# A change to a kernel

A Trainium2 kernel in raw Bass. Each change is traced through the code before it is run; then its result is given, and at the end why.

## The inputs

From the reference program:

~~~python
kernel_name = 'mk_cond_seq_d2_seqx_r4_4bc551'
~~~

The reference program's inputs, by name, type and shape:

~~~text
x: float32 [2, 1024, 288]
cond_1152: float32 [2, 288]
L0_cond_W_qkv: float32 [288, 864]
L0_cond_b_qkv: float32 [864]
L0_cond_W_proj: float32 [288, 288]
L0_cond_b_proj: float32 [288]
L0_cond_W_fc1: float32 [288, 1152]
L0_cond_b_fc1: float32 [1152]
L0_cond_W_fc2: float32 [1152, 288]
L0_cond_b_fc2: float32 [288]
L0_cond_W_ada: float32 [288, 1728]
L0_cond_b_ada: float32 [1728]
L1_cond_qkv_w: float32 [288, 864]
L1_cond_qkv_b: float32 [864]
L1_cond_proj_w: float32 [288, 288]
L1_cond_proj_b: float32 [288]
L1_cond_fc1_w: float32 [288, 1152]
L1_cond_fc1_b: float32 [1152]
L1_cond_fc2_w: float32 [1152, 288]
L1_cond_fc2_b: float32 [288]
L1_cond_ada_w: float32 [288, 1728]
L1_cond_ada_b: float32 [1728]
~~~

## The kernel

This version passes the check below. Parts that the changes do not touch are left out, as marked.

~~~python
from contextlib import ExitStack
import concourse.bass as bass
from concourse import mybir
F32 = mybir.dt.float32
F16 = mybir.dt.float16
BF16 = mybir.dt.bfloat16
ALU = mybir.AluOpType
ACT = mybir.ActivationFunctionType
AX = mybir.AxisListType
P = 128
B, L, C = 2, 1024, 288
H, D = 16, 18
FF = 4 * C
NT = B * L // P
TB = L // P
KB = 2
R = C - KB * P
EPS = 1e-6
HS, WS = 16.0, 64.0
UN = 1.0 / (HS * WS)
HG = 4
MROWS = 3 * HG
NPAIR = B * H // 2
BPAIR = H // 2
HROWS = 64
SW = 32
# ... lines 27 to 29 left out
BPARTS = -(-2 * H // PG)
NPART = 2 * BPARTS
KR = 3 * D
MR = 2
# ... lines 34 to 36 left out
RING = 5
# ... lines 38 to 40 left out
VW = 32
NW_QKV, NW_FC1, NW_FC2 = 3 * C, FF, C
def hidden_blocks_kernel(nc, x, cond, qkv_w, qkv_b, proj_w, proj_b, fc1_w, fc1_b, fc2_w, fc2_b,
                         ada_w, ada_b, identity, ones_rows, lo_rows, max_rows, zeros, out):
    gelus = [ACT.Gelu_apprx_tanh, ACT.Gelu]
    with ExitStack() as ctx:
        def sb(name, shape, dt=F32):
            return ctx.enter_context(nc.sbuf_tensor(name, shape, dt))
        def sem(name):
            return ctx.enter_context(nc.semaphore(name))
        x_sb = sb("x_sb", [P, NT, C])
        tokens = sb("tokens", [P, 10240])
        mlp_area = sb("mlp_area", [P, 16384], BF16)
        stack_area = sb("stack_area", [P, RING * 2 * L], F16)
        v_sb = sb("v_sb", [P, NT, H, D])
# ... lines 56 to 58 left out
        w_proj_area = sb("w_proj", [P, 5 * C], F16)
        w_proj = w_proj_area[:].rearrange("p (k n) -> p k n", k=5)
# ... lines 61 to 64 left out
        ada = sb("ada", [P, B, 6, C])
        fc2_bias = sb("fc2_bias", [P, C])
        ident = sb("ident", [P, P])
        ident16 = sb("ident16", [P, P], F16)
        ones_raw = sb("ones_raw", [P, R])
        ones_blk = sb("ones_blk", [P, R], F16)
        lo_row = sb("lo_row", [P, 1])
        power = sb("power", [P, 1])
        eps_pair = sb("eps_pair", [P, 2])
        bn = sb("bn", [P, 2, 6])
        mv = sb("mv", [P, 2, 2])
        mean_var = sb("mean_var", [P, NT, 2])
        rstd = sb("rstd", [P, NT])
        carrier = sb("carrier", [P, 1])
# ... lines 79 to 92 left out
        tail = tokens[:, (5 * B * L + 5 * 2 * C) // 2:]
# ... lines 94 to 105 left out
        hs = [free[:, 4 * C + C * i:5 * C + C * i].bitcast(F16).rearrange("p (s n) -> p s n", s=2)
              for i in range(2)]
        hT = [free[:, 6 * C + 320 * i:6 * C + 320 * (i + 1)].bitcast(F16).rearrange("p (k n) -> p k n", k=5)
              for i in range(2)]
        y_sb = free[:, 3520:3520 + 2 * C].rearrange("p (a n) -> p a n", a=2)
        free2 = mlp_area[:]
        h2T = free2[:, 9216:11776].bitcast(F16).rearrange("p (k n) -> p k n", k=5)
        gs = free2[:, 0:2 * FT * 512].bitcast(F16).rearrange("p (f s n) -> p f s n", f=FT, s=2)
        mlp_hs = [free2[:, 13824 + 2 * C * i:13824 + 2 * C * (i + 1)].bitcast(F16).rearrange("p (s n) -> p s n", s=2)
                  for i in range(4)]
        g_sb = [free2[:, 11776 + 1024 * i:11776 + 1024 * (i + 1)].bitcast(F32) for i in range(2)]
        free_v = v_sb[:].rearrange("p t h d -> p (t h d)")
        ada_cols = free_v[:, 2048:2048 + 2 * C].rearrange("p (r n) -> p r n", r=2)
        free3 = [mlp_area[:].bitcast(F32), tokens[:]]
# ... lines 120 to 125 stand in the diff
        def bank(i):
            return ps[:, i, :]
        HALF = 3 * C // 2
        def bank16(i, dt):
            return ps[:, i, :].bitcast(dt)
# ... lines 131 to 149 left out
        FIRST_BANKS = (4, 5, 6, 7)
        MLP_BANKS = (0, 1, 6, 7)
        HC, NPIECE, NSTEP, MT, KBUF = 32, 4, 16, 7, 3
# ... lines 153 to 169 left out
        proj_low = [w_proj_area[:, 2 * C:4 * C], free_v[:, 4224:4224 + C].bitcast(F16)]
# ... lines 171 to 193 left out
        msa_in = [sem(f"msa_in{b}") for b in range(B)]
        late_in, gate_in = sem("late_in"), sem("gate_in")
        stat_raw, stat_agg, stat_ready, rstd_ready = (sem("stat_raw"), sem("stat_agg"), sem("stat_ready"),
                                                      sem("rstd_ready"))
        xn_done = [sem(f"xn_done{i}") for i in range(3)]
        h_ready = [sem(f"h_ready{i}") for i in range(3)]
        hi_ready = [sem(f"hi_ready{i}") for i in range(3)]
        lo_ready = [sem(f"lo_ready{i}") for i in range(3)]
        turned = [sem(f"turned{i}") for i in range(3)]
        hT_ready = [sem(f"hT_ready{i}") for i in range(3)]
        qkv_mm, qk_ready, v_ready = sem("qkv_mm"), sem("qk_ready"), sem("v_ready")
# ... lines 205 to 209 left out
        max_mm, max_done, neg_done, split_done = (sem("max_mm"), sem("max_done"), sem("neg_done"),
                                                  sem("split_done"))
        parts_ready, max_turned, max_row = sem("parts_ready"), sem("max_turned"), sem("max_row")
# ... lines 213 to 218 stand in the diff
        out_done = sem("out_done")
        CONSTS = 16 * 3
        FULL, MIXED = 1, 6
        def head_rows_job(w, b, i):
            src = []
            for a in range(4):
                first, end = HC * a, HC * (a + 1)
                src.append((slice(first, first + D), w.rearrange("(r a d) n -> a d r n", r=4, a=4)[a][:, 2 * i:2 * i + 2]))
                pad = first + D
# ... lines 228 to 281 left out
        def row_orders(m):
            first, end = 126 * m, min(126 * (m + 1), 3 * C)
# ... lines 284 to 298 left out
        def loaded(l, i):
            if (l, i) in ACT_JOBS[0:QKV_JOBS]:
                return w_first[i], 16 * len(JOBS[l][i][0])
            jobs = (JOBS[0] + JOBS[1])[QKV_JOBS:NJ * l + i + 1]
# ... lines 303 to 308 stand in the diff
        EARLY_BANKS, SIDE_BANKS = (0, 1, 7, 2, 3, 4, 5, 6), (0, 1, 7)
        SCORES_FIRST = -1
        def part_rows(n):
            return min(PROWS, 2 * C - PROWS * (n % BPARTS))
        def part_place(p, x, j):
            u, g = divmod(2 * (2 * (p % BPAIR) + j) + x, PG)
            return BPARTS * (p // BPAIR) + u, D * g
        def parts_used(p):
            return sorted({part_place(p, x, j)[0] for x in range(2) for j in range(2)})
        FIRST_PAIR = [min(p for p in range(NPAIR) if n in parts_used(p)) for n in range(NPART)]
        PAIRS_OF = [[p for p in range(NPAIR) if n in parts_used(p)] for n in range(NPART)]
# ... lines 320 to 337 left out
        def plan_banks():
# ... lines 339 to 341 left out
            at = {b: ALL_SLOTS[0] for b in EARLY_BANKS}
# ... lines 343 to 353 left out
        def freed(step):
# ... lines 355 to 360 left out
            if step[0] == "O":
                return o_ready, step[1] + 1
            if step[0] == "T":
                return hT_ready[0], step[1] + 1
            if step[0] == "V":
                return v_ready, step[1] + 1
            return ada_sum, 2
        def stack_copy(p, x, j, i):
            n, first = part_place(p, x, j)
            low = i == (2 if x else 1)
            to = HROWS * j + D * i
# ... lines 372 to 379 stand in the diff
            return cols[:, :, half, :, e, :]
        def heads_of(dst, x):
            return dst.rearrange("p (h x d) -> p x h d", x=2, d=D)[:, x]
        def columns_of(src, x):
            return src[:, C * x:C * (x + 1)].rearrange("p (h d) -> p h d", d=D)
        block = ctx.enter_context(nc.Block())
        @block.sync
        def _(sp):
# ... lines 388 to 393 left out
            def store_ada(l, r):
                sp.wait_ge(ada_sum, 2 * l + r + 1)
                for g, place in enumerate(ADA_PLACES[r]):
                    sp.dma_start(ada_rows[l, :, place, :], ada_cols[SW * g:SW * g + B, r, :]).then_inc(ada_stored, 16)
                sp.wait_ge(ada_stored, 16 * (6 * l + (6 if r else 2)))
            def spread_ada(l, b, first, end, done):
                sp.dma_start(*spread_of(l, b, first, end)).then_inc(done, 16)
# ... lines 401 to 414 left out
            def load_tokens(q):
                sp.dma_start(x_sb[:, 4 * q:4 * q + 4, :], x_v[:, 4 * q:4 * q + 4, :]).then_inc(x_in[q], 16)
# ... lines 417 to 454 left out
            for b in range(B):
                spread_ada(0, b, 2, 6, late_in)
            store_maxima(0)
            for p in range(NPAIR):
                if p + 2 < NPAIR:
# ... lines 460 to 462 left out
                if p + 1 < NPAIR:
                    store_maxima(p + 1)
            sp.wait_ge(part_mm, QC * NPART)
# ... lines 466 to 472 stand in the diff
            for r in range(2):
                store_ada(1, r)
            sp.wait_ge(h_ready[0], NT)
            sp.wait_ge(proj_y, NT)
            for b in range(B):
                spread_ada(1, b, 0, 3, msa_in[b])
            sp.wait_ge(h_ready[2], NT)
            for b in range(B):
# ... lines 481 to 485 left out
            def fetch_q(i):
# ... lines 487 to 489 left out
                for a in range(4):
                    sp.dma_start(q_rows[i % 2][HC * a:HC * a + D], src[a]).then_inc(q_in[i % 2], 16)
# ... lines 492 to 499 left out
            def fetch_v(i):
# ... lines 501 to 503 left out
                for g in range(4):
                    sp.dma_start(v_rows[HC * g:HC * g + D], src[g]).then_inc(v_in, 16)
# ... lines 506 to 545 left out
        def _(pool):
# ... lines 547 to 563 left out
            def finish_weights(i):
                src = raw(0, i)
                pool.wait_ge(w_scaled, 4 * (i + 1) if i < KB else 4 * KB + 3)
# ... lines 567 to 578 left out
            def invert(t, n):
                pool.wait_ge(stat_ready, n + 1)
                nc.gpsimd.tensor_tensor(rstd[:, bass.ds(t, 1)], mean_var[:, t, 1:2],
                                        power[:], ALU.pow).then_inc(rstd_ready, 1)
            def split_part(n):
# ... lines 584 to 587 left out
                for c in range(QC):
                    cols = slice(512 * c, 512 * (c + 1))
                    pool.wait_ge(part_taken, QC * n + c + 1)
                    nc.gpsimd.tensor_copy(part_hi[n % 2][rows, cols], part_f[rows, cols]).then_inc(part_high, 1)
                    pool.wait_ge(part_high, QC * n + c + 1)
# ... lines 593 to 598 stand in the diff
                parts = max_parts[:].rearrange("p t (j q) -> p q t j", q=MR)
                pool.wait_ge(neg_done, p + 1)
                nc.gpsimd.tensor_scalar(scaled, neg, 1.0 / ONE_ROW, None, ALU.mult).then_inc(split_done, 1)
                if p:
                    pool.wait_ge(max_turned, p)
                pool.wait_ge(split_done, 2 * p + 1)
                nc.gpsimd.tensor_copy(parts[:, 0], scaled).then_inc(split_done, 1)
                pool.wait_ge(split_done, 2 * p + 2)
# ... lines 607 to 614 stand in the diff
                    pool.wait_ge(cell_wide, 2 * k)
                nc.gpsimd.tensor_tensor(cell_scale, cell_inv, pair_mask[:].unsqueeze(1).to_broadcast([P, CELLS, 2]),
                                        ALU.mult).then_inc(scale_ready, 1)
                pool.wait_ge(scale_ready, k + 1)
                e = split_cells(cells[k % 2])
                nc.gpsimd.tensor_tensor(e, e, cell_scale.unsqueeze(2).to_broadcast([P, CELLS, H, 2]), ALU.mult
# ... lines 621 to 633 left out
            def first_rstd(b):
                tiles = slice(TB * b, TB * (b + 1))
                pool.wait_ge(stat_ready, TB * (b + 1))
                nc.gpsimd.tensor_tensor(rstd[:, tiles].unsqueeze(2), mean_var[:, tiles, 1:2],
                                        power[:].unsqueeze(1).to_broadcast([P, TB, 1]), ALU.pow).then_inc(rstd_ready, TB)
# ... lines 639 to 641 left out
            nc.gpsimd.memset(flat[:, :, D + 1:VW], 0.0).then_inc(v_padded, 1)
# ... lines 643 to 646 left out
            for l in range(2):
                if l == 0:
# ... lines 649 to 651 left out
                    pool.wait_ge(ada_mm, 2)
                    for p in range(NPAIR):
                        if p + 2 in FIRST_PAIR:
# ... lines 655 to 669 stand in the diff
                            pool.wait_ge(x_mid, NT + t + 1)
                        for t in OUT_AT.get(k - 2, ()):
                            pool.wait_ge(rstd_ready, 3 * NT + t + 1)
# ... lines 673 to 678 left out
                        for t in OUT_AT.get(k, ()):
                            add_projection(1, t)
                        for t in OUT_AT.get(k - 1, ()):
                            invert(t, 3 * NT + t)
# ... lines 683 to 688 left out
                def add_mlp(t):
                    n = NT * l + t
                    pool.wait_ge(fc2_y, n + 1)
                    nc.gpsimd.tensor_tensor(y_sb[:, t % 2, :], y_sb[:, t % 2, :], ada[:, t // TB, 5, :],
                                            ALU.mult).then_inc(fc2_g, 1)
                    pool.wait_ge(fc2_g, n + 1)
                    nc.gpsimd.tensor_tensor(x_sb[:, t, :], x_sb[:, t, :], y_sb[:, t % 2, :],
                                            ALU.add).then_inc(x_new, 1)
                if l:
                    pool.wait_ge(gate_in, 16 * B)
                add_mlp(0)
                if l == 0:
# ... lines 701 to 704 left out
                    nc.gpsimd.memset(tokens[:, 0:8192], 0.0).then_inc(zeros_set, 1)
# ... lines 706 to 715 left out
        def _(dve):
# ... lines 717 to 728 left out
            def statistics(t, n):
                nc.vector.bn_stats(bn[:, 0, :], x_sb[:, t, :]).then_inc(stat_raw, 1)
                dve.wait_ge(stat_raw, n + 1)
                nc.vector.memset(carrier[:], 0.0)
                nc.vector.bn_aggr(mv[:, 0, :], bn[:, 0, :]).then_inc(stat_agg, 1)
                dve.wait_ge(stat_agg, n + 1)
                nc.vector.tensor_tensor(mean_var[:, t, :], mv[:, 0, :], eps_pair[:], ALU.add
                                        ).then_inc(stat_ready, 1)
            def normalise(ph, t, u, n, k, b, s):
                nc.vector.scalar_tensor_tensor(xn[u], x_sb[:, t, :], mean_var[:, t, 0:1], ada[:, b, s + 1, :],
                                               ALU.subtract, ALU.mult).then_inc(xn_done[ph], 1)
                dve.wait_ge(rstd_ready, k + 1)
                dve.wait_ge(xn_done[ph], n + 1)
                nc.vector.scalar_tensor_tensor(hn[u], xn[u], rstd[:, bass.ds(t, 1)], ada[:, b, s, :],
                                               ALU.mult, ALU.add).then_inc(h_ready[ph], 1)
            def low_part(ph, i, n, parts=None):
                both = parts or parts_of(ph, i)
                dve.wait_ge(hi_ready[ph], n + 1)
                nc.vector.tensor_tensor(both[:, 1, :], hn[i % 2], both[:, 0, :], ALU.subtract
                                        ).then_inc(lo_ready[ph], 1)
            def ada_round(l, r, bk):
# ... lines 750 to 756 left out
                nc.vector.scalar_tensor_tensor(cols, bank(bk)[rows, 0:C], ada_factor[rows, r:r + 1], cols,
                                               ALU.mult, ALU.add).then_inc(ada_sum, 1)
            def reduce_scores(p, t, half, j, bk):
# ... lines 760 to 762 left out
                nc.vector.reduce_max(row_max[:, p % 2, t, j, half:half + 1], bank(bk), AX.X).then_inc(max_done, 1)
# ... lines 764 to 769 left out
            def normalise_o(p, bk):
                o = bank(bk).rearrange("p (t j d) -> p t j d", j=2, d=VW)
                recip = o_recip[:].rearrange("p (t j) -> p t j", j=2)
                dve.wait_ge(o_turned, p + 1)
                if p == 0:
# ... lines 775 to 782 stand in the diff
            def split_weights(l, i):
                src, n, dst_hi, dst_lo, (done, count) = JOBS[l][i]
                dve.wait_ge(*loaded(l, i))
                if l:
                    dve.wait_ge(done, count)
                nc.vector.tensor_scalar(dst_hi, raw(l, i), WS, None, ALU.mult).then_inc(w_high, 1)
                jobs_done["high"] += 1
                dve.wait_ge(w_high, jobs_done["high"])
                if dst_lo is None:
                    nc.vector.tensor_scalar(w_mask[:, 0:n], dst_hi, lo_row[:, 0:1], None, ALU.mult
# ... lines 793 to 798 left out
            def low_weights(i):
# ... lines 800 to 807 left out
                nc.vector.scalar_tensor_tensor(dst_lo, raw(1, i), WS, dst_hi, ALU.mult, ALU.subtract
                                               ).then_inc(w_ready, 1)
            def attention():
                for s in ALL_SLOTS:
# ... lines 812 to 815 left out
                    for step in other_of(s):
                        if step[0] == "A":
                            ada_round(0, 1, BANK_OF[step])
# ... lines 819 to 824 stand in the diff
                if not peeled:
# ... lines 826 to 859 stand in the diff
                dve.wait_ge(x_new, t + 1)
                statistics(t, 2 * NT + t)
            def mlp_chunk(l, c, last):
                for f in range(FT):
                    n = FT * (4 * l + c) + f
                    if l == 0 and f in (1, 3) and (not isinstance(c, int) or c):
                        new_statistics(4 * c - 2 + f // 2)
                    if not last and f % 2 == 0:
                        i = f // 2
                        if i:
                            low_part(2, i - 1, NT * l + 4 * (c + 1) + i - 1)
                        if i < 4:
                            mlp_normalise(l, 4 * (c + 1) + i, i)
# ... lines 873 to 884 left out
                    nc.vector.scalar_tensor_tensor(gs[:, f, 1, :], g_sb[f % 2], HS, gs[:, f, 0, :],
                                                   ALU.mult, ALU.subtract).then_inc(g_split, 1)
# ... lines 887 to 891 left out
                for i in range(6 if last else 4):
                    if i < 4:
# ... lines 894 to 897 left out
                        nc.vector.scalar_tensor_tensor(y_sb[:, i % 2, :], bank(4 + i % 2)[:, 0:C], UN,
                                                       fc2_bias[:], ALU.mult, ALU.add).then_inc(fc2_y, 1)
# ... lines 900 to 974 left out
            def close_statistics(b):
                dve.wait_ge(stat_raw, TB * (b + 1))
                for t in range(TB * b, TB * (b + 1)):
                    nc.vector.bn_aggr(mean_var[:, t, :], bn_first[:, t, :]).then_inc(stat_agg, 1)
                dve.wait_ge(stat_agg, TB * (b + 1))
                nc.vector.tensor_scalar(mean_var[:, TB * b:TB * (b + 1), 1:2], mean_var[:, TB * b:TB * (b + 1), 1:2], EPS,
                                        None, ALU.add).then_inc(stat_ready, TB)
            for r, places in enumerate(ADA_PLACES):
                for g, place in enumerate(places):
                    rows = slice(SW * g, SW * (g + 1))
                    nc.vector.memset(ada_factor[rows, r:r + 1], 1.0 if place in (2, 5) else HS).then_inc(ada_consts, 1)
# ... lines 986 to 991 left out
            for l in range(2):
# ... lines 993 to 1004 left out
                else:
                    head_attention()
                    dve.wait_ge(late_in, 32 * B)
                    for i in range(6):
                        if i < 4:
                            mlp_normalise(1, i, i)
                        if 0 < i < 5:
                            low_part(2, i - 1, NT + i - 1)
                        if i > 1:
                            take_projection(1, TB + i - 2, i % 2, False)
                    for t in range(TB + 2, NT + 2):
                        mid_statistics(t - 2)
                        if TB + 4 <= t < NT:
# ... lines 1018 to 1035 stand in the diff
                    for r in range(2):
                        ada_round(1, r, 6 + r)
                    split_weights(1, 2)
                with dve.Fori(1, 3) as c:
# ... lines 1040 to 1042 left out
        def _(act):
# ... lines 1044 to 1047 left out
            act.wait_ge(cond_in, 16 * B)
            nc.scalar.activation(silu_t[:].rearrange("p (k n b) -> p k n b", k=3, b=B), cond_t[:].rearrange(
                "p (k b) -> p k b", b=B).unsqueeze(2).to_broadcast([96, 3, SW // B, B]), ACT.Silu).then_inc(silu_ready, 1)
            act.wait_ge(ada_sum, 1)
            for g, place in enumerate(ADA_PLACES[0]):
                nc.scalar.dma_start(ada_rows[0, :, place, :], ada_cols[SW * g:SW * g + B, 0, :]).then_inc(ada_stored, 16)
            steps = [0]
            def scale_weights(l, i):
# ... lines 1056 to 1066 left out
                else:
                    chain(nc.scalar.activation(w_mask[:, 0:NW_QKV], src, ACT.Copy))
                    chain(nc.scalar.activation(w_mask[:, 0:NW_QKV], w_mask[:, 0:NW_QKV], ACT.Copy,
                                               scale=lo_row[:, 0:1]))
# ... lines 1071 to 1084 left out
            def take_rows(i, m):
# ... lines 1086 to 1090 left out
                for first, end, order in orders:
# ... lines 1092 to 1095 left out
                    taken = nc.scalar.activation(dst, src, ACT.Copy, scale=UN)
# ... lines 1097 to 1107 left out
            def take_columns(t, bk):
                act.wait_ge(turned[0], NT + t + 1)
                if t % PT_ == 0 and t > PT_:
                    act.wait_ge(rows_mm, MT * (1 if t == 2 * PT_ else 3))
                nc.scalar.activation(head_columns(t), bank16(bk, F16)[:, 0:5 * P].rearrange(
                    "p (k t a) -> p k a t", k=5, a=4), ACT.Copy).then_inc(hT_ready[0], 1)
            def exponents_of_cells(k):
                act.wait_ge(cell_sub, k + 1)
                nc.scalar.activation(cells[k % 2], cells[k % 2], ACT.Exp, scale=D ** -0.5).then_inc(cell_exp, 1)
# ... lines 1117 to 1141 left out
            def high_part(ph, i, n, gap, parts=None):
                act.wait_ge(h_ready[ph], n + 1)
                if gap:
                    act.wait_ge(turned[ph], n + 1 - gap)
                nc.scalar.activation((parts or parts_of(ph, i))[:, 0, :], hn[i % 2], ACT.Copy).then_inc(hi_ready[ph], 1)
            def take_v(t, bk):
                if t == 0:
# ... lines 1149 to 1155 stand in the diff
                                     ACT.Copy).then_inc(hT_ready[ph], 1)
            def take_part(n, c, bk):
                rows = slice(0, part_rows(n))
# ... lines 1159 to 1161 left out
                nc.scalar.activation(part_f[rows, 512 * c:512 * (c + 1)], bank(bk)[rows], ACT.Copy, scale=QS * UN
                                     ).then_inc(part_taken, 1)
            def take_maxima(p, bk):
# ... lines 1165 to 1169 left out
                nc.scalar.activation(max_rows_sb, bank16(bk, F16)[0:2 * MR, :], ACT.Copy).then_inc(max_row, 1)
            def exponents(p, n):
# ... lines 1172 to 1174 left out
                for c in range(QC):
# ... lines 1176 to 1178 left out
                    nc.scalar.activation(
                        probs[:, n % 2, 2 * c:2 * c + 2, :].rearrange("p h n -> p (h n)"),
                        ps[:, 2 + 2 * c:4 + 2 * c, :].rearrange("p b n -> p (b n)"),
                        ACT.Exp, scale=D ** -0.5 / (QS * QS)).then_inc(probs_ready, 1)
            def copy_o(p):
# ... lines 1184 to 1186 left out
                nc.scalar.activation(o_cols[:, p % 2, :], bank(6), ACT.Copy).then_inc(o_copied, 1)
            def attention():
                for s in ALL_SLOTS:
# ... lines 1190 to 1193 left out
                    for step in other_of(s):
                        if step[0] == "V":
                            take_v(step[1], BANK_OF[step])
# ... lines 1197 to 1210 stand in the diff
                    n = FT * (4 * l + c) + f
                    act.wait_ge(fc1_mm, n + 1)
                    if l or not isinstance(c, int) or c or f > 1:
                        act.wait_ge(g_split, n if f == 0 else n - 1)
                    nc.scalar.activation(g_sb[f % 2], bank(2 + f % 2), gelus[l], scale=UN).then_inc(g_ready, 1)
                    if f == 0 and (l or not isinstance(c, int) or c):
                        act.wait_ge(fc2_mm, NT * l + 4 * c)
                    act.wait_ge(g_ready, n + 1)
                    nc.scalar.activation(gs[:, f, 0, :], g_sb[f % 2], ACT.Copy, scale=HS).then_inc(g_hi, 1)
                    if l and isinstance(c, int) and c == 0 and f + 1 in JOB_TURNS:
                        high_weights(JOB_TURNS[f + 1])
                    if not last and f % 2 == 1:
                        high_part(2, f // 2, NT * l + t1 + f // 2, 4)
                    if last and l == 0 and f == 0:
                        act.wait_ge(turned[2], NT)
# ... lines 1226 to 1242 left out
            for l in range(2):
                if l == 0:
                    for t in range(-1, NT + 2):
                        if 0 <= t < NT:
                            high_part(0, t % 2, t, 2 if t > 1 else 0)
                        if 0 <= t - 2 < NT:
                            take_hT(0, t % 2, t - 2, hT_all[:, :, (t - 2) * P:(t - 1) * P])
# ... lines 1250 to 1253 left out
                        if t == STORE_AT:
                            act.wait_ge(part_done, 1)
                            for j in range(2):
# ... lines 1257 to 1275 stand in the diff
                    for i in range(4):
                        high_part(2, i, NT + i, 4)
                    for i in range(4):
                        take_hT(2, MLP_BANKS[i], NT + i, h2T[:, :, P * i:P * (i + 1)])
                mlp_chunk(l, 0, False)
                with act.Fori(1, 3) as c:
# ... lines 1282 to 1284 left out
        def _(pe):
            def turn(ph, u, n, first, parts=None, banks=2):
                pe.wait_ge(lo_ready[ph], n + 1)
                if not first:
                    pe.wait_ge(hT_ready[ph], n + 1 - banks)
                at = bank16(u, F16)
                both = parts or hs[u]
                for s in range(2):
                    for k in range(KB):
                        blk = KB * s + k
                        nc.tensor.transpose(at[:, blk * P:(blk + 1) * P], both[:, s, k * P:(k + 1) * P], ident16[:])
                for i, part in enumerate((both[:, 0, KB * P:C], both[:, 1, KB * P:C], both[:, 0, KB * P:C],
                                          ones_blk[:])):
                    mm = nc.tensor.transpose(at[R * i:R * (i + 1), 4 * P:5 * P], part, ident16[:])
                mm.then_inc(turned[ph], 1)
            PRODUCTS = [(0, 0), (2, 0), (0, 2), (1, 1), (3, 1), (1, 3), (4, 4)]
            def cell_scores(k):
# ... lines 1302 to 1310 left out
                for m in range(4):
                    for g in range(4):
                        at = 4 * g + m
                        mm = nc.tensor.matmul(bank(4 + k % 2)[HC * g:HC * (g + 1), P * m:P * (m + 1)],
# ... lines 1315 to 1318 left out
            def cell_values(k):
# ... lines 1320 to 1326 left out
                at = bank(6 + k % 2).rearrange("p (m x g) -> p m g x", m=4, g=4)
                for m in range(4):
                    for a in range(4):
                        mm = nc.tensor.matmul(at[HC * a:HC * (a + 1), m], v_cells[i % 2][:, 16 * a + 4 * j + m, :],
                                              p_wide[:, 4 * m + a], start=True, stop=True)
                mm.then_inc(ev_mm, 1)
            def rows_mms(i, m):
                n = MT * i + m
                first, end = 126 * m, min(126 * (m + 1), 3 * C)
# ... lines 1336 to 1339 left out
                for x, (a, w) in enumerate(PRODUCTS):
                    mm = nc.tensor.matmul(bank(2 + n % 2)[0:end - first, :], w_qkv[:, w, first:end], piece_columns(i)[:, a, :],
                                          start=(x == 0), stop=(x == len(PRODUCTS) - 1))
                mm.then_inc(rows_mm, 1)
            def out_mms(t):
# ... lines 1345 to 1355 left out
                for x, (r, s, part) in enumerate(steps):
                    mm = nc.tensor.matmul(bank(2 + t % 2)[:, 0:C], attn[b][:, s, r, cols],
# ... lines 1358 to 1375 left out
            def value_mms(t, bk):
                for i, (a, w) in enumerate(PRODUCTS):
                    mm = nc.tensor.matmul(bank(bk)[:, 0:C], hT_all[:, a, t * P:(t + 1) * P], w_v[:, w, :],
                                          start=(i == 0), stop=(i == len(PRODUCTS) - 1))
                mm.then_inc(v_mm, 1)
            def part_mms(n, c, bk, first, end):
                t0 = L * (n // BPARTS) + 512 * c
                row, rows = PROWS * (n % BPARTS), part_rows(n)
                for i in range(first, end):
                    a, w = PRODUCTS[i]
                    mm = nc.tensor.matmul(bank(bk)[0:rows], w_qk[:, w, row:row + rows], hT_all[:, a, t0:t0 + 512],
# ... lines 1387 to 1396 left out
            def turn_maxima(p, bk):
                pe.wait_ge(parts_ready, p + 1)
                for t in range(TB):
                    mm = nc.tensor.transpose(bank16(bk, F16)[0:2 * MR, t * P:(t + 1) * P], max_parts[:, t, :],
                                             ident16[:])
                mm.then_inc(max_turned, 1)
            def turn_o(p, bk):
                pe.wait_ge(o_copied, p + 1)
                o = bank(bk).rearrange("p (c q n) -> p q c n", c=QC, q=TB // QC)
                for q in range(TB // QC):
                    mm = nc.tensor.transpose(o[:, q], o_cols[:, p % 2, q * P:(q + 1) * P], ident[:])
                mm.then_inc(o_turned, 1)
            def scores(p, n, c):
# ... lines 1410 to 1414 left out
                for j in range(2):
                    rows = slice(HROWS * j, HROWS * j + SR)
                    mm = nc.tensor.matmul(bank(2 + 2 * c + j), stacks[rows, p % RING, 1, n * P:(n + 1) * P],
                                          stacks[rows, p % RING, 0, c * 512:(c + 1) * 512], start=True, stop=True)
                mm.then_inc(scores_ready, 1)
            def weigh(p, n):
# ... lines 1421 to 1423 left out
                for c in range(QC):
                    for j in range(2):
                        at = VW * (2 * c + j)
                        mm = nc.tensor.matmul(bank(6)[at:at + VW, :],
# ... lines 1428 to 1430 left out
            def conditioning(l, r, bk):
                pe.wait_ge(*ada_loads(l, r))
                for k in range(3):
                    for g in range(len(ADA_PLACES[r])):
                        mm = nc.tensor.matmul(bank(bk)[SW * g:SW * (g + 1), 0:C], silu_t[:, SW * k:SW * (k + 1)],
# ... lines 1436 to 1438 left out
            def side(steps):
                for step in steps:
# ... lines 1441 to 1443 left out
                    if step[0] == "V":
                        pe.wait_ge(hT_ready[0], step[1] + 1)
# ... lines 1446 to 1457 left out
            def attention():
                for s in ALL_SLOTS:
                    maxima, part = maxima_of(s), part_of(s)
# ... lines 1461 to 1469 left out
                    if s == SCORES_FIRST:
                        pe.wait_ge(v_ready, NT)
# ... lines 1472 to 1475 left out
                    if SCORES_FIRST <= s < NPAIR * SLOTS - 1:
                        scores(*divmod(s + 1, SLOTS), 0)
                    side(maxima[2:3])
                    if SCORES_FIRST <= s < NPAIR * SLOTS - 1:
                        scores(*divmod(s + 1, SLOTS), 1)
                    side(maxima[3:4])
                weigh(NPAIR - 1, SLOTS - 1)
# ... lines 1483 to 1501 stand in the diff
                    n = FT * (4 * l + c) + f
                    if isinstance(c, int) and c == 0 and f < 2:
                        pe.wait_ge(proj_y, NT * (l + 1) - 1 + f)
                    elif l or not isinstance(c, int) or c or f > 1:
                        pe.wait_ge(g_ready, n if f == 0 else n - 1)
                    for i, (a, w) in enumerate(PRODUCTS):
                        mm = nc.tensor.matmul(bank(2 + f % 2), w_fc1[:, w, f * P:(f + 1) * P], h2T[:, a, :],
                                              start=(i == 0), stop=(i == len(PRODUCTS) - 1))
                    mm.then_inc(fc1_mm, 1)
                if not last:
                    if l == 0 and not isinstance(c, int):
# ... lines 1513 to 1515 left out
                if last and l == 0:
                    pe.wait_ge(hT_ready[2], NT)
# ... lines 1518 to 1522 left out
                for i in range(4):
# ... lines 1524 to 1526 left out
                    for f in range(FT):
                        for a, w in ((0, 0), (1, 0), (0, 1)):
                            mm = nc.tensor.matmul(bank(4 + i % 2)[:, 0:C], gs[:, f, a, i * P:(i + 1) * P],
                                                  w_fc2[:, w, f, :], start=(f == 0 and (a, w) == (0, 0)),
                                                  stop=(f == FT - 1 and (a, w) == (0, 1)))
                    mm.then_inc(fc2_mm, 1)
# ... lines 1533 to 1546 left out
            for l in range(2):
                if l == 0:
                    for t in range(NT):
                        turn(0, t % 2, t, t < 2)
                        if t in PARTS_AT:
# ... lines 1552 to 1554 left out
                            pe.wait_ge(hT_ready[0], TB // 2 * (c + 1))
                            part_mms(0, c, 6 + c, 0, len(PRODUCTS))
                    attention()
                else:
                    head_attention()
                    pe.wait_ge(hT_ready[0], 2 * NT)
                    for t in range(TB, TB + 4):
                        out_mms(t)
                    for i in range(4):
                        turn(2, MLP_BANKS[i], NT + i, True, mlp_hs[i])
                    for t in range(TB + 4, NT):
# ... lines 1566 to 1584 stand in the diff
                    pe.wait_ge(hT_ready[2], 8)
                    for r in range(2):
                        conditioning(1, r, 6 + r)
                with pe.Fori(1, 3) as c:
# ... lines 1589 to 1624 left out
~~~

## The check

Each version is built for the chip and then run in the instruction-level simulator with its race detector on. The run must end, and the outputs must be finite and agree with the reference within bounds. A version can fail by a data race, a semaphore race, a deadlock, NaN or inf, wrong values, a read of memory that it has not written, or a refusal by the build. The simulator fills memory that was never written with NaN and refuses most reads of bytes that still belong to an earlier tile.

## Change 1, to the kernel above

~~~diff
--- before.py
+++ after.py
@@ -120,6 +120,11 @@
         ada_w_sb = [f[0:96, 0:3 * 6 * C].rearrange("p (k n) -> p k n", k=3) for f in free3]
         bn_first = free_v[:, 0:6 * NT].rearrange("p (t n) -> p t n", n=6)
         raw_first = [free_v[:, 6 * NT + NW_QKV * i:6 * NT + NW_QKV * (i + 1)] for i in range(2)]
+        att_parts = v_sb[:].rearrange("p t h d -> p t (h d)").bitcast(F16).rearrange("p t (s n) -> p t s n", s=2)
+        o_flat = [tail[:, 2 * L + L // 2 + 2 * C // 2 * i:2 * L + L // 2 + C * (i + 1)] for i in range(2)]
+        freed_cols = tokens[:, 3 * 6 * C:5 * B * L // 2 + 5 * C]
+        hT_att = [freed_cols[:, 320 * i:320 * (i + 1)].bitcast(F16).rearrange("p (k n) -> p k n", k=5) for i in range(2)]
+        y_att = freed_cols[:, 640:640 + 2 * C].rearrange("p (a n) -> p a n", a=2)
         def parts_of(ph, i):
             return mlp_hs[i] if ph == 2 else hs[i]
         ps = ctx.enter_context(nc.psum_tensor("ps", [P, 8, 512], F32))
@@ -213,6 +218,7 @@
         scores_ready, probs_ready, pv_done = sem("scores_ready"), sem("probs_ready"), sem("pv_done")
         o_copied, o_turned, recip_done, o_ready = (sem("o_copied"), sem("o_turned"), sem("recip_done"),
                                                    sem("o_ready"))
+        att_high, att_split, att_last = sem("att_high"), sem("att_split"), sem("att_last")
         proj_mm, proj_y, x_mid = sem("proj_mm"), sem("proj_y"), sem("x_mid")
         fc1_mm, g_ready, g_hi, g_split = sem("fc1_mm"), sem("g_ready"), sem("g_hi"), sem("g_split")
         fc2_mm, fc2_y, fc2_g, x_new = sem("fc2_mm"), sem("fc2_y"), sem("fc2_g"), sem("x_new")
@@ -303,6 +309,8 @@
             return w_in, 16 * sum(len(job[0]) for job in jobs)
         SLOTS = KT
         NS = TB * 2 * 2
+        TAIL_TILES = 0
+        MLP_AT = {6: 0, 8: 1, 10: 2, 12: 3}
         S_LEAD, M_LEAD, P_LEADS, O_LAG = 12, 3, (24, 20), SLOTS + 1
         ALL_SLOTS = range(SLOTS - P_LEADS[0], NPAIR * SLOTS)
         HOLD = {"S": 0.45, "P": 1.3, "M": 1.2, "O": 2.0, "V": 0.6, "A": 1.0}
@@ -372,8 +380,13 @@
             return stacks[to:to + D, p % RING, x, :], (part_lo if low else part_hi)[n % 2][first:first + D, :]
         def stacked(p):
             return stack_in[p % RING], 16 * 12 * (p // RING + 1)
-        def attended(l, t):
-            return v_sb[:, t, :, 0:D]
+        def pair_parts(p, x):
+            t0, first = TB * (p // BPAIR), 2 * D * (p % BPAIR)
+            return att_parts[:, t0:t0 + TB, x, first:first + 2 * D]
+        def pair_values(p):
+            return o_flat[p % 2].rearrange("p (t n) -> p t n", t=TB)
+        def attention_split(t):
+            return att_split, NPAIR // 2 if t < TB else NPAIR - 1
         def attn_cells(b, s, k):
             half, e = k // 4 % 2, k % 4
             cols = attn[b][:, s].rearrange("p r (h f t e g) -> p (r h) f t e g", h=H, f=2, t=2, e=4)
@@ -466,7 +479,7 @@
             for r in range(2):
                 load_ada(1, r)
             load_weights(1, 0, 1)
-            sp.wait_ge(lo_ready[1], NT)
+            sp.wait_ge(turned[1], NT)
             for r in range(2):
                 load_ada_bias(1, r)
             load_weights(1, 1, QKV_JOBS)
@@ -593,6 +606,12 @@
                     last = nc.gpsimd.tensor_tensor(part_lo[n % 2][rows, cols], part_f[rows, cols],
                                                    part_hi[n % 2][rows, cols], ALU.subtract)
                 last.then_inc(part_done, 1)
+            def split_attended(p):
+                pool.wait_ge(o_ready, p + 1)
+                nc.gpsimd.tensor_copy(pair_parts(p, 0), pair_values(p)).then_inc(att_high, 1)
+                pool.wait_ge(att_high, p + 1)
+                nc.gpsimd.tensor_tensor(pair_parts(p, 1), pair_values(p), pair_parts(p, 0), ALU.subtract
+                                        ).then_inc(att_split, 1)
             def split_maxima(p):
                 neg = neg_max[:].rearrange("p (t j) -> p t j", j=2)
                 scaled = neg_scaled[:].rearrange("p (t j) -> p t j", j=2)
@@ -607,8 +626,13 @@
                 nc.gpsimd.tensor_tensor(parts[:, 1], scaled, parts[:, 0], ALU.subtract).then_inc(parts_ready, 1)
             def add_projection(l, t):
                 pool.wait_ge(proj_y, NT * l + t + 1)
-                nc.gpsimd.tensor_tensor(x_sb[:, t, :], x_sb[:, t, :], y_sb[:, t % 2, :], ALU.add
+                y = y_sb if l else y_att
+                nc.gpsimd.tensor_tensor(x_sb[:, t, :], x_sb[:, t, :], y[:, t % 2, :], ALU.add
                                         ).then_inc(x_mid, 1)
+            def invert_two(t, n):
+                pool.wait_ge(stat_ready, n + 2)
+                nc.gpsimd.tensor_tensor(rstd[:, t:t + 2].unsqueeze(2), mean_var[:, t:t + 2, 1:2],
+                                        power[:].unsqueeze(1).to_broadcast([P, 2, 1]), ALU.pow).then_inc(rstd_ready, 2)
             def scale_cells(k):
                 pool.wait_ge(cell_recip, k + 1)
                 if k:
@@ -655,15 +679,16 @@
                             split_part(FIRST_PAIR.index(p + 2))
                         if p + 1 < NPAIR:
                             split_maxima(p + 1)
+                        if p:
+                            split_attended(p - 1)
                         if 0 <= p - FIRST_JOB < NJ - QKV_JOBS:
                             split_weights(0, QKV_JOBS + p - FIRST_JOB, QKV_JOBS + p - FIRST_JOB + 1)
-                    add_projection(0, 0)
-                    add_projection(0, 1)
-                    with pool.Fori(2, NT) as t:
-                        add_projection(0, t)
-                        invert(t - 2, NT + t - 2)
-                    for t in (NT - 2, NT - 1):
-                        invert(t, NT + t)
+                    for t in range(0, NT + 4, 2):
+                        if t < NT:
+                            add_projection(0, t)
+                            add_projection(0, t + 1)
+                        if t > 3:
+                            invert_two(t - 4, NT + t - 4)
                 else:
                     for k in range(1, NSTEP + 2):
                         for t in OUT_AT.get(k - 1, ()):
@@ -775,8 +800,9 @@
                     dve.wait_ge(ada_stored, 16 * 6)
                 nc.vector.reciprocal(recip.unsqueeze(3), o[:, :, :, D:D + 1]).then_inc(recip_done, 1)
                 dve.wait_ge(recip_done, p + 1)
-                t0, h = TB * (p // BPAIR), 2 * (p % BPAIR)
-                nc.vector.tensor_tensor(v_sb[:, t0:t0 + TB, h:h + 2, 0:D], o[:, :, :, 0:D],
+                if p > 1:
+                    dve.wait_ge(att_split, p - 1)
+                nc.vector.tensor_tensor(pair_values(p).rearrange("p t (j d) -> p t j d", j=2), o[:, :, :, 0:D],
                                         recip.unsqueeze(3).to_broadcast([P, TB, 2, D]), ALU.mult
                                         ).then_inc(o_ready, 1)
             jobs_done = {"high": 0, "masked": 0}
@@ -819,6 +845,7 @@
                         if step[0] == "O":
                             normalise_o(step[1], BANK_OF[step])
                 normalise_o(NPAIR - 1, 7)
+                last_low()
             def take_projection(l, t, u, peeled):
                 n = NT * l + t
                 dve.wait_ge(proj_mm, n + 1)
@@ -826,34 +853,17 @@
                     dve.wait_ge(x_mid, n - 1)
                 elif l:
                     dve.wait_ge(x_new, NT)
-                nc.vector.scalar_tensor_tensor(y_sb[:, u, :], bank(2 + u)[:, 0:C], UN, ada[:, t // TB, 2, :],
-                                               ALU.mult, ALU.mult).then_inc(proj_y, 1)
-            def proj_low(l, t, u):
-                dve.wait_ge(hi_ready[1], NT * l + t + 1)
-                nc.vector.scalar_tensor_tensor(hs[u][:, 1, :].rearrange("p (h d) -> p h d", d=D),
-                                               attended(l, t), HS,
-                                               hs[u][:, 0, :].rearrange("p (h d) -> p h d", d=D),
-                                               ALU.mult, ALU.subtract).then_inc(lo_ready[1], 1)
-            def proj_step(l, s, u):
-                def inside(lag):
-                    return not isinstance(s, int) or 0 <= s - lag < NT
-                n = 2 * NT * l + NT + s - 5
-                if inside(5):
-                    dve.wait_ge(x_mid, NT * l + s - 4)
-                    nc.vector.bn_stats(bn[:, 0, :], x_sb[:, s - 5, :]).then_inc(stat_raw, 1)
-                if inside(0):
-                    proj_low(l, s, u)
-                if inside(5):
-                    dve.wait_ge(stat_raw, n + 1)
-                if inside(3):
-                    take_projection(l, s - 3, 1 - u, isinstance(s, int) and s - 3 < 2)
-                elif inside(5):
-                    nc.vector.memset(carrier[:], 0.0)
-                if inside(5):
-                    nc.vector.bn_aggr(mv[:, 0, :], bn[:, 0, :]).then_inc(stat_agg, 1)
-                    dve.wait_ge(stat_agg, n + 1)
-                    nc.vector.tensor_tensor(mean_var[:, s - 5, :], mv[:, 0, :], eps_pair[:], ALU.add
-                                            ).then_inc(stat_ready, 1)
+                y = y_sb if l else y_att
+                nc.vector.scalar_tensor_tensor(y[:, u, :], bank(2 + u if l or t >= TAIL_TILES else 1)[:, 0:C], UN,
+                                               ada[:, t // TB, 2, :], ALU.mult, ALU.mult).then_inc(proj_y, 1)
+            def last_low():
+                p = NPAIR - 1
+                dve.wait_ge(att_last, 1)
+                nc.vector.tensor_tensor(pair_parts(p, 1), pair_values(p), pair_parts(p, 0), ALU.subtract
+                                        ).then_inc(att_last, 1)
+            def first_mid_statistics(t):
+                dve.wait_ge(x_mid, t + 1)
+                statistics(t, NT + t)
             def mlp_normalise(l, t, i):
                 normalise(2, t, i % 2, NT * l + t, 2 * NT * l + NT + t, t // TB, 3)
             def new_statistics(t):
@@ -1018,18 +1028,15 @@
                             take_projection(1, t, t % 2, False)
                 if l == 0:
                     dve.wait_ge(late_in, 16 * B)
-                    for t in range(6):
-                        proj_step(l, t, t % 2)
-                    with dve.Fori(3, TB - 2) as i:
-                        for u in range(2):
-                            proj_step(l, 2 * i + u, u)
-                    for t in range(NT - 4, NT + 5):
-                        proj_step(l, t, t % 2)
-                        i = t - (NT - 4)
-                        if 1 < i < 6:
-                            low_part(2, i - 2, NT * l + i - 2)
-                        if i < 4:
-                            mlp_normalise(l, i, i)
+                    for t in range(TAIL_TILES, NT + 4):
+                        if 2 <= t < NT + 2:
+                            first_mid_statistics(t - 2)
+                        if t < NT:
+                            take_projection(0, t, t % 2, t < 2)
+                        if t - 1 in MLP_AT:
+                            low_part(2, MLP_AT[t - 1], MLP_AT[t - 1])
+                        if t in MLP_AT:
+                            mlp_normalise(0, MLP_AT[t], MLP_AT[t])
                 dve.wait_ge(fc2_bias_in, 16 * (l + 1))
                 mlp_chunk(l, 0, False)
                 if l == 0:
@@ -1149,7 +1156,7 @@
                     act.wait_ge(ada_mm, 1)
                 act.wait_ge(v_mm, t + 1)
                 nc.scalar.activation(v_pad[:, t, :, 0:D], bank(bk)[:, 0:C].rearrange("p (h d) -> p h d", d=D),
-                                     ACT.Copy, scale=UN).then_inc(v_ready, 1)
+                                     ACT.Copy, scale=HS * UN).then_inc(v_ready, 1)
             def take_hT(ph, u, n, dst):
                 act.wait_ge(turned[ph], n + 1)
                 nc.scalar.activation(dst, bank16(u, F16)[:, 0:5 * P].rearrange("p (k n) -> p k n", k=5),
@@ -1197,14 +1204,12 @@
                         if step[0] == "M":
                             take_maxima(step[1], BANK_OF[step])
                 copy_o(NPAIR - 1)
-            def proj_step(l, s, u):
-                if not isinstance(s, int) or s < NT:
-                    if not isinstance(s, int) or l or s > 1:
-                        act.wait_ge(turned[1], NT * l + s - 1)
-                    nc.scalar.activation(hs[u][:, 0, :].rearrange("p (h d) -> p h d", d=D), attended(l, s),
-                                         ACT.Copy, scale=HS).then_inc(hi_ready[1], 1)
-                if not isinstance(s, int) or s:
-                    take_hT(1, 1 - u, NT * l + s - 1, hT[1 - u])
+            def last_high():
+                p = NPAIR - 1
+                act.wait_ge(o_ready, NPAIR)
+                nc.scalar.activation(pair_parts(p, 0), pair_values(p), ACT.Copy).then_inc(att_last, 1)
+            def take_attended(t):
+                take_hT(1, t % 2, t, hT_att[t % 2])
             def mlp_chunk(l, c, last):
                 t1 = 4 * (c + 1)
                 for f in range(FT):
@@ -1257,19 +1262,16 @@
                                 for i in range(3):
                                     nc.scalar.dma_start(*stack_copy(0, 0, j, i)).then_inc(stack_in[0], 16)
                     attention()
-                    act.wait_ge(o_ready, NPAIR)
-                    for t in range(2):
-                        proj_step(l, t, t)
-                    with act.Fori(1, TB - 2) as i:
-                        for u in range(2):
-                            proj_step(l, 2 * i + u, u)
-                    for i in range(6):
-                        if i < 5:
-                            proj_step(l, NT - 4 + i, i % 2)
-                        if 0 < i < 5:
-                            high_part(2, i - 1, NT * l + i - 1, 0)
-                        if i > 1:
-                            take_hT(2, FIRST_BANKS[i - 2], NT * l + i - 2, h2T[:, :, P * (i - 2):P * (i - 1)])
+                    for t in range(TAIL_TILES, NT + 5):
+                        if t == max(2, TAIL_TILES):
+                            last_high()
+                        if t < NT:
+                            take_attended(t)
+                        if t - 3 in MLP_AT:
+                            high_part(2, MLP_AT[t - 3], MLP_AT[t - 3], 0)
+                        if t - 5 in MLP_AT:
+                            i = MLP_AT[t - 5]
+                            take_hT(2, FIRST_BANKS[i], i, h2T[:, :, P * i:P * (i + 1)])
                 else:
                     head_attention()
                     act.wait_ge(proj_mm, NT + TB)
@@ -1483,19 +1485,30 @@
                 for b in SIDE_BANKS:
                     pe.wait_ge(*freed(LAST_USERS[b]))
                 turn_o(NPAIR - 1, 7)
-            def proj_mms(l, t, u, first):
-                n = NT * l + t
-                pe.wait_ge(hT_ready[1], n + 1)
-                if not first:
-                    pe.wait_ge(proj_y, n - 1)
+            def turn_attended(t, bk, taken):
+                pe.wait_ge(*attention_split(t))
+                if t >= TB:
+                    pe.wait_ge(att_last, 2)
+                if taken:
+                    pe.wait_ge(hT_ready[1], taken)
+                at = bank16(bk, F16)
+                both = att_parts[:, t]
+                for s in range(2):
+                    for k in range(KB):
+                        blk = KB * s + k
+                        nc.tensor.transpose(at[:, blk * P:(blk + 1) * P], both[:, s, k * P:(k + 1) * P], ident16[:])
+                for i, part in enumerate((both[:, 0, KB * P:C], both[:, 1, KB * P:C], both[:, 0, KB * P:C],
+                                          ones_blk[:])):
+                    mm = nc.tensor.transpose(at[R * i:R * (i + 1), 4 * P:5 * P], part, ident16[:])
+                mm.then_inc(turned[1], 1)
+            def proj_mms(t, bk):
+                pe.wait_ge(hT_ready[1], t + 1)
+                if t > 1:
+                    pe.wait_ge(proj_y, t - 1)
                 for i, (a, w) in enumerate(PRODUCTS):
-                    mm = nc.tensor.matmul(bank(2 + u)[:, 0:C], hT[u][:, a, :], w_proj[:, w, :],
+                    mm = nc.tensor.matmul(bank(bk)[:, 0:C], hT_att[t % 2][:, a, :], w_proj[:, w, :],
                                           start=(i == 0), stop=(i == len(PRODUCTS) - 1))
                 mm.then_inc(proj_mm, 1)
-            def proj_step(l, s, u):
-                if not isinstance(s, int) or s > 1:
-                    proj_mms(l, s - 2, u, isinstance(s, int) and s < 4)
-                turn(1, u, NT * l + s, isinstance(s, int) and s < 2)
             def mlp_chunk(l, c, last):
                 pe.wait_ge(hT_ready[2], NT * l + 4 * (c + 1))
                 for f in range(FT):
@@ -1566,19 +1579,13 @@
                         out_mms(t)
                 if l == 0:
                     pe.wait_ge(w_ready, PROJ_JOBS)
-                    for t in range(4):
-                        proj_step(l, t, t % 2)
-                    with pe.Fori(2, TB - 2) as i:
-                        for u in range(2):
-                            proj_step(l, 2 * i + u, u)
-                    for i in range(4):
-                        proj_step(l, NT - 4 + i, i % 2)
-                        if i > 1:
-                            turn(2, FIRST_BANKS[i - 2], NT * l + i - 2, True, mlp_hs[i - 2])
-                    for u in range(2):
-                        proj_mms(l, NT - 2 + u, u, False)
-                    for i in (2, 3):
-                        turn(2, FIRST_BANKS[i], NT * l + i, True, mlp_hs[i])
+                    for t in range(TAIL_TILES, NT + 2):
+                        if t >= TAIL_TILES + 2:
+                            proj_mms(t - 2, 2 + t % 2)
+                        if t < NT:
+                            turn_attended(t, t % 2, max(0, t - 1))
+                        if t - 4 in MLP_AT:
+                            turn(2, FIRST_BANKS[MLP_AT[t - 4]], MLP_AT[t - 4], True, mlp_hs[MLP_AT[t - 4]])
                 pe.wait_ge(w_ready, NJ + HEAD_JOBS + 3 if l else NJ)
                 mlp_chunk(l, 0, False)
                 if l == 0:
~~~

### Trace

**Step 1. The diff, hunk by hunk.**
- Views: `att_parts` (fp16 over `v_sb`), `o_flat` (in `tail`), `hT_att` and `y_att` (in `freed_cols` of `tokens`).
- Semaphores `att_high`, `att_split`, `att_last`; constants `TAIL_TILES = 0` and `MLP_AT`.
- Helpers `pair_parts`, `pair_values`, `attention_split` replace `attended`.
- SP: the wait on `lo_ready[1]` becomes one on `turned[1]`.
- Pool: `split_attended`, `invert_two`, `y_att` in `add_projection`, and an unrolled tail.
- DVE: `normalise_o` writes `o_flat`; `last_low` and `first_mid_statistics` are new; `proj_step` goes, and the tail is unrolled.
- ACT: `take_v` scale `HS * UN`; `last_high` and `take_attended`; a new tail.
- PE: `turn_attended` on banks 0/1, `proj_mms` on banks 2/3, a new tail.

**Step 2. Do the new views fit?** `v_sb` has 16·288 floats. One tile is 288 floats, or 576 halves, split as `(s n)` with n = 288. `pair_parts` takes 36 columns at 36·(p % 8), which are heads 2(p % 8) and the next one.
`tail` starts at float (10240+2880)/2 = 6560 and has 3680 floats. `o_flat` takes 2560..2848 and 2848..3136, and 288 = 8·36.
`freed_cols` runs from 5184 to 6560, 1376 floats; `hT_att` takes 0..640 and `y_att` 640..1216. All are in bounds. The other views in `tail` are in lines left out.

**Step 3. Who else uses `freed_cols`?** The sizes put five fp16 planes of 2048 tokens in 0..5120, and five planes of 2C, the shape `w_qk` has in `part_mms`, in 5120..6560. The layer-1 conditioning weights `f[0:96, 0:3*6*C]` stop at 5184, so they do not reach `hT_att`.
ACT writes `hT_att[0]` after `turned[1]` ≥ 1, carried by a PE instruction issued after every `part_mms`; the Trainium skill says on its TensorE page that matmuls complete in program order. DVE writes `y_att` after `proj_mm` ≥ 1, later still. No earlier reader is left. Where `raw(1, 0)` lies is left out.

**Step 4. Is `v_sb` free when Pool writes it?** Its older contents include `bn_first`, `raw_first` and `ada_cols` (2048..2624). The guard `dve.wait_ge(ada_stored, 16 * 6)` stays in `normalise_o` for p = 0, ahead of `o_ready`. `split_attended(0)` waits `o_ready` ≥ 1, so the order reaches Pool through DVE. Later reuse starts at `load_ada_bias(1, r)`, after `turned[1]` ≥ 16: every transpose of `att_parts` has then completed. The old `lo_ready[1]` would never rise now, and this printed wait on it was replaced.

**Step 5. Pairs through `o_flat`.** Pool runs `split_attended(p - 1)` for p = 1..15, so pairs 0..14, and `att_split` ends at 15. DVE at p = 2 waits `att_split` ≥ 1 (pair 0, same buffer); at p = 9 ≥ 8 (pair 7); at p = 15 ≥ 14 (pair 13). The overwrite is covered.
Pool waits `att_high` between its copy and its subtract. Fp32 minus fp16 into fp16 is legal elementwise work, all of it in SBUF.

**Step 6. Can the new Pool wait close a cycle in attention?** With SLOTS = 8 taken from `KT`, `O_LAG` places pair p−1's output near slot 8p+1. In iteration p, Pool first does `split_maxima(p + 1)`, whose M step sits near 8(p+1)−3 = 8p+5. The `o_ready` wait therefore concerns an earlier slot than the M step that Pool has just fed. The following iteration feeds M of pair p+2 at 8p+13. The slot formulas themselves are partly left out; the printed leads show no cycle.

**Step 7. The last pair.** DVE finishes `normalise_o(15, 7)` and waits `att_last` ≥ 1. ACT at t = 0 and 1 needs `turned[1]` 1 and 2. PE gives these after `att_split` ≥ 8, without `att_last`, since t < TB. At t = 2 ACT runs `last_high` after `o_ready` ≥ 16 and raises `att_last` to 1; DVE then subtracts and raises it to 2. PE demands 2 for t ≥ 8 only, the tiles pair 15 touches. The two increments are ordered by DVE's wait, so no other increment can meet it.

**Step 8. PE, ACT and banks in the tail.** PE at t: `proj_mms(t-2)`, then `turn_attended(t)`. Banks 0 and 1 start free because `freed(LAST_USERS[b])` was awaited for 0, 1 and 7. At t = 2, `taken` = 1 says tile 0 left bank 0; at t = 15, 14 says tile 13 left bank 1.
`hT_att[t % 2]` is rewritten after `turned[1]` ≥ t+1, which follows `proj_mms(t-2)` on PE. Bank 2+t%2 is rewritten after `proj_y` ≥ t−1, for the matmul's own t: tile 9 waits 8, so tile 7 is consumed. DVE reads `bank(2 + u)`, since t ≥ 0 always. `y_att` waits `x_mid` ≥ t−1. Each reuse has its wait.

**Step 9. Does `low_part` at DVE t = 7 hang, when ACT's `high_part` comes at t = 9?** DVE has by then issued `take_projection(7)`, so `proj_y` is 8. ACT t = 9 needs `turned[1]` 10. PE t = 9 needs `proj_y` ≥ 6, `hT_ready[1]` ≥ 8 and `att_last` 2. All are available, so `hi_ready[2]` reaches 1.
PE t = 10 then waits `lo_ready[2]` ≥ 1, from DVE t = 7. Middle trip: DVE 11 needs ACT 13, which needs PE 13, which needs `proj_y` 10 (DVE 9) and passes PE 12, needing `lo_ready[2]` 2 (DVE 9). Last: DVE 13 needs ACT 15, PE 15, `proj_y` 12 (DVE 11); PE 14 needs `lo_ready[2]` 3 (DVE 11). PE turns the fourth tile at t = 16 and ACT takes it at t = 17, both inside their ranges. Every edge points backwards.

**Step 10. Pool and statistics.** At Pool t = 4: adds 4 and 5 need `proj_y` 6 (DVE t = 5), then `invert_two(0, 16)` needs `stat_ready` 18 (DVE t = 3). `mlp_normalise(0, 0, 0)` at DVE t = 6 waits `rstd_ready` 17 and finds 18. At t = 10, tile 2 needs 19; Pool's t = 6 makes 20 after `proj_y` 8. The last trip, t = 18, inverts 14 and 15, and DVE's statistics for 15 come at t = 17. Totals are 32 `stat_ready` and 32 `rstd_ready`, as layer 1's offsets expect. In `statistics`, each read-after-write has its own wait.

**Step 11. Values.** V is scaled by HS and the ones column is not, so `o_flat` holds HS·o. The parts are fp16(HS·o) and its remainder, as the old `scale=HS` pair was; UN still divides by HS·WS. The third transpose group keeps the hi, lo, hi, ones order of `turn`. The arithmetic agrees.

**Step 12. Later counts.** Layer 0 still leaves `proj_mm`, `proj_y` and `x_mid` at 16, and the MLP waits `proj_y` 15 and 16 before banks 2 and 3. Layer 1 returns to `y_sb`. Whether a hidden line still waits on `hi_ready[1]` or `lo_ready[1]` cannot be seen.

**Step 13. Weighing.** No printed line gives a race, a cycle or a wrong scale. The riskiest access is `o_flat` in `tail`, reused by pairs two apart: `dve.wait_ge(att_split, p - 1)` closes that reuse, while its hidden neighbours are the remaining doubt. Next comes `ada_cols` over `att_parts`, closed by `sp.wait_ge(turned[1], NT)`. The forecast is that it passes.

Verdict before the run: it passes the check (chance of passing: 77 in 100).

### Result

The version passed the check.

## Why change 1 passed

A near version failed with a semaphore race:

~~~text
SemaphoreRace: Activation (I-5152) increments semaphore 212:att_high from 15 to 16 and is not ordered after Pool (I-974)'s wait for it >= 15, which can be met by Pool (I-972) (incremented it to 15) and also by this update: on hardware the wait may pass after either.
~~~

From that version to this one (the hunks that bear on the fault; 4 others are left out):

~~~diff
--- before.py
+++ after.py
@@ -219,5 +219,5 @@
         o_copied, o_turned, recip_done, o_ready = (sem("o_copied"), sem("o_turned"), sem("recip_done"),
                                                    sem("o_ready"))
-        att_high, att_split = sem("att_high"), sem("att_split")
+        att_high, att_split, att_last = sem("att_high"), sem("att_split"), sem("att_last")
         proj_mm, proj_y, x_mid = sem("proj_mm"), sem("proj_y"), sem("x_mid")
         fc1_mm, g_ready, g_hi, g_split = sem("fc1_mm"), sem("g_ready"), sem("g_hi"), sem("g_split")
@@ -386,5 +387,5 @@
             return o_flat[p % 2].rearrange("p (t n) -> p t n", t=TB)
         def attention_split(t):
-            return att_split, NPAIR // 2 if t < TB else NPAIR
+            return att_split, NPAIR // 2 if t < TB else NPAIR - 1
         def attn_cells(b, s, k):
             half, e = k // 4 % 2, k % 4
@@ -858,7 +859,7 @@
             def last_low():
                 p = NPAIR - 1
-                dve.wait_ge(att_high, p + 1)
+                dve.wait_ge(att_last, 1)
                 nc.vector.tensor_tensor(pair_parts(p, 1), pair_values(p), pair_parts(p, 0), ALU.subtract
-                                        ).then_inc(att_split, 1)
+                                        ).then_inc(att_last, 1)
             def first_mid_statistics(t):
                 dve.wait_ge(x_mid, t + 1)
@@ -1209,5 +1208,5 @@
                 p = NPAIR - 1
                 act.wait_ge(o_ready, NPAIR)
-                nc.scalar.activation(pair_parts(p, 0), pair_values(p), ACT.Copy).then_inc(att_high, 1)
+                nc.scalar.activation(pair_parts(p, 0), pair_values(p), ACT.Copy).then_inc(att_last, 1)
             def take_attended(t):
                 take_hT(1, t % 2, t, hT_att[t % 2])
@@ -1489,4 +1488,6 @@
             def turn_attended(t, bk, taken):
                 pe.wait_ge(*attention_split(t))
+                if t >= TB:
+                    pe.wait_ge(att_last, 2)
                 if taken:
                     pe.wait_ge(hT_ready[1], taken)
~~~

The last head pair is the delicate place. Pool splits pairs 0 to 14, while pair 15 is split by ACT in `last_high` and by DVE in `last_low`. Both streams need a "high part written" signal.

In the near version both used `att_high`. Pool's copy for pair 14 raises it to 15 and Pool then waits `att_high` ≥ 15. ACT's `last_high` waits only `o_ready` ≥ `NPAIR`. That gives no order against Pool's pair 14: `normalise_o(15, 7)` waits `att_split` ≥ 14, which is pair 13. So ACT's increment could supply the fifteenth count. The message says so: Activation's increment "is not ordered after Pool (I-974)'s wait for it >= 15", which Pool (I-972) or that update can meet. The subtract could then start before Pool's copy is complete (not run).

Here `last_high` and `last_low` increment `att_last`. In the printed lines only Pool raises `att_high` and `att_split`. `att_last` is ordered in itself: DVE waits 1 before raising it to 2. `attention_split` asks for `NPAIR - 1`, and `turn_attended` adds `pe.wait_ge(att_last, 2)` for t ≥ 8.

The deciding rule comes from the message: on `att_high`, where every increment is 1, an increment beyond the count that Pool's wait asks for must be ordered after that wait or after the increments that the wait counted; if it is ordered after neither, the wait can pass on it.

On a chip. No chip run of this version is shown, and a pass in the simulator leaves that open.

The trace in hindsight. The forecast was right. Step 7 decided it by following `att_last` from ACT's 1 to DVE's 2 and PE's wait for 2; step 5 supplied `att_split` ending at 15. Neither step asked who else could raise `att_high` while Pool waits for 15, the risk that the near run exposes. Step 6 rested on the left-out slot formulas and a guessed `KT` of 8. Steps 2, 3 and 12 left open the neighbours in `tail`, the place of `raw(1, 0)` and hidden waits on the old semaphores. The pass settles all of these for the simulator only.

To carry over. When the last item of a semaphore-counted loop moves to another engine, check whether its increment is ordered, for every earlier wait on that semaphore, after the wait or after the increments that the wait counted; if it is ordered after neither, a wait can pass on the wrong increment unless the item counts on its own semaphore.
